# A change to a kernel

A Trainium2 kernel in raw Bass. Each change is traced through the code before it is run; then its result is given, and at the end why.

## The inputs

The reference program's inputs, by name, type and shape:

~~~text
L0_attn_x: float32 [16, 256, 256]
L0_attn_W_q: float32 [256, 256]
L0_attn_W_kv: float32 [256, 256]
L0_attn_W_o: float32 [256, 256]
L0_ffn_select_weight: float32 [8, 256, 8]
L0_ffn_select_mean_diff: float32 [8, 256]
L0_ffn_imp_center: float32 [8]
L0_ffn_imp_slope: float32 [8]
L0_ffn_lora_update: float32 [8, 256, 8]
L0_ffn_lora_degen: float32 [8, 256, 8]
L0_ffn_bias_w: float32 [8, 256]
L0_ffn_debias_w: float32 [8, 256]
L1_attn_W_qkv: float32 [768, 256]
L1_attn_W_o: float32 [256, 256]
L1_ffn_W_fc: float32 [1024, 256]
L1_ffn_W_proj: float32 [256, 1024]
~~~

## The kernel

This version passes the check below. Parts that the changes do not touch are left out, as marked.

~~~python
from contextlib import ExitStack
import numpy as np
import concourse.bass as bass
from concourse import mybir
F32 = mybir.dt.float32
BF16 = mybir.dt.bfloat16
F32R = mybir.dt.float32r
ALU = mybir.AluOpType
ACT = mybir.ActivationFunctionType
AX = mybir.AxisListType
P = 128
BATCHES, T, D = 16, 256, 256
SIDES = T // P
CH = D // P
HEADS, HD = 16, 16
BINS = HD // 2
EXPERTS, SEL, RANK = 8, 8, 8
HIDDEN = 1024
HCH = HIDDEN // P
GROUP = 64
PARTS = 6
STACK = PARTS * HD
UNITS = HEADS * SIDES
GCOLS = EXPERTS * SEL + EXPERTS + EXPERTS * RANK
G_M, G_U = EXPERTS * SEL, EXPERTS * SEL + EXPERTS
MIX = EXPERTS * RANK + EXPERTS
LN_EPS = 1e-5
RMS_EPS = float(np.finfo(np.float32).eps)
HALF_UP = 0.5 * (1 + 2.0 ** -8)
def shape_constants():
    ident = np.eye(P)
    upto = np.triu(np.ones((P, P)))
    below = np.triu(np.ones((P, P)), 1)
    n = np.arange(HD)[:, None]
    k = np.arange(1, BINS)[None, :]
    angle = 2 * np.pi * n * k / HD
    fwd = np.zeros((HD, 2, BINS))
    fwd[:, 0, 0] = 1
    fwd[:, 1, 0] = (-1.0) ** n[:, 0]
    fwd[:, 0, 1:] = np.sqrt(2) * np.cos(angle)
    fwd[:, 1, 1:] = -np.sqrt(2) * np.sin(angle)
    fwd /= np.sqrt(HD)
    inv = np.zeros((HD, 2, BINS))
    inv[:, 0, 0] = 1
    inv[:, 1, 0] = (-1.0) ** n[:, 0]
    inv[:, 0, 1:] = np.cos(angle)
    inv[:, 1, 1:] = -np.sin(angle)
    inv /= HD
    out = [ident, upto, below, np.tile(np.arange(EXPERTS, 0, -1.0), (P, 1))]
    for m in (fwd, inv):
        full = np.zeros((HEADS, HD, 2, HEADS, BINS))
        for h in range(HEADS):
            full[h, :, :, h, :] = m
        full = full.reshape(CH, P, D)
        out += [full[c] for c in range(CH)]
    return np.concatenate(out, axis=1).astype(np.float32)
CONST_COLS = 3 * P + EXPERTS
DFT_COLS = 2 * CH * D
LAG = dict(p=0, a=1, g=2, b=3, e=4, c=5)
ORDER = (
    "e_score_0 a_xt g_x1t e_score_1 c_x3t e_score_2 g_gate a_proj_0 c_hid_0 e_score_3 e_score_4 a_proj_1 "
    "e_out_0 e_score_5 e_score_6 b_stack_0 b_stack_1 c_hid_1 e_score_7 g_mixt e_score_8 b_stack_2 "
    "b_stack_3 g_mix b_stack_4 b_stack_5 b_stack_6 b_stack_7 e_out_1 b_max_0 b_max_1 g_x2t e_score_9 "
    "b_max_2 e_score_10 c_hid_2 b_max_3 e_score_11 g_qkv_0 e_score_12 b_max_4 b_max_5 e_out_2 e_score_13 "
    "b_max_6 e_score_14 c_hid_3 e_score_15 b_max_7 b_max_8 a_cum e_out_3 b_max_9 b_max_10 g_qkv_1 "
    "e_outt_0 b_max_11 e_outt_1 b_max_12 g_qkv_2 b_max_13 e_ont b_max_14 a_prt b_max_15 e_wo b_maxt_t "
    "c_ms a_attn c_y "
    "b_keep e_exp_0 a_xt_sb g_x1t_sb c_x3t_sb e_exp_1 e_exp_2 a_proj_sb_0 b_v c_relu_0 e_exp_3 g_exp "
    "e_exp_4 a_proj_sb_1 c_hi_0 a_squares e_exp_5 e_exp_6 b_stack_sb_0 b_stack_sb_1 g_mixt_sb e_exp_7 "
    "b_stack_sb_2 b_stack_sb_3 b_stack_sb_4 b_stack_sb_5 b_stack_sb_6 b_stack_sb_7 c_hsq_0 c_relu_1 "
    "e_exp_8 g_x2t_sb e_exp_9 e_exp_10 c_hi_1 c_hsq_1 e_exp_11 c_relu_2 e_exp_12 e_exp_13 g_qkv_sb_0 "
    "e_exp_14 e_exp_15 c_hi_2 c_hsq_2 c_relu_3 g_qkv_sb_1 c_hi_3 c_hsq_3 e_ont_sb g_qkv_sb_2 a_prt_sb "
    "a_xt_lo g_gate1_0 c_x3t_lo g_gate1_1 g_gate1_2 g_gate1_3 g_gate1_4 b_split_q_0 g_gate1_5 b_split_q_1 "
    "g_gate2_0 g_gate2_1 b_split_q_2 g_gate2_2 b_split_q_3 g_gate2_3 b_split_k_0 g_gate2_4 a_sums "
    "g_gate2_5 g_gate2_6 g_gate2_7 b_split_k_1 b_split_k_2 b_split_k_3 e_out_sb_0 g_res2 g_bn g_mean "
    "g_norm2 b_max_read_0 b_max_read_1 g_x2t_lo e_out_sb_1 b_max_read_2 b_max_read_3 a_spectra_0 "
    "b_max_read_4 b_max_read_5 a_spectra_1 b_max_read_6 e_out_sb_2 b_max_read_7 b_max_read_8 a_cross "
    "b_max_read_9 e_out_sb_3 b_max_read_10 a_products_0 e_outt_den_0 a_products_1 b_max_read_11 "
    "e_outt_norm_0 e_outt_den_1 e_outt_norm_1 b_max_read_12 b_max_read_13 b_max_read_14 b_max_read_15 "
    "b_maxt_0 b_maxt_1 b_maxt_sb e_res c_ms_read e_bn e_mean a_res1 a_bn a_mean e_norm a_norm1 c_res c_bn "
    "c_mean "
    "c_h_0 c_lo_0 a_root_0 a_root_1 g_pow2 a_root_2 c_h_1 a_root_3 c_add_1 c_lo_1 c_h_2 c_add_2 c_lo_2 "
    "c_h_3 c_add_3 c_lo_3 c_hsum e_pow a_pow1 c_rms c_pow c_norm "
    "p_load g_write b_rows g_read c_store "
).split()
PER = dict(
    x_in=16, qkv_out=16, pos_in=16, max_in=32, y_out=16,
    xt_ready=1, proj_ready=2, proj_sb=2, cum_ready=1, prt_ready=1, attn_ready=1, x1t_ready=1, gate_ready=1,
    mixt_ready=1, ffn_ready=1, x2t_ready=1, qkv_ready=3,
    xt_sb=1, squares=1, prt_sb=1, x1t_sb=1, x1_sq=2, gate_exp=1, mixt_sb=1, x2t_sb=1, qkv_sb=3,
    norm_ss=2, crossed=3, norm_rs=4, spectra=2, products=2, a_pow=1, a_var=2, a_moments=2, a_eps=1, g_pow=1, g_var=2, g_moments=2, g_eps=1, x1_done=2, gate_arg=1, mix_done=1,
    gate_read=1, attn_read=1, ffn_read=2, x2_done=2,
    xb_copied=1, gate_step=15, q_rest=2, k_rest=2, max_hi=1, den_done=2, q_part=2, k_part=2, q_stack=3, k_stack=2, v_ready=1, split_read=1,
    stackt_ready=8, stackt_sb=8, max_ready=16, max_read=16, maxt_split=1, maxt_ready=1, maxt_sb=1,
    score_ready=16, probs=16, out_ready=4, out_sb=4, outt_ready=2, outt_norm=2, ont_ready=1,
    ont_sb=1, wo_ready=1, wo_read=1, e_var=2, e_moments=2, e_eps=1, e_pow=1, x3_done=2, c_res_done=2,
    x3t_ready=1, xt_lo=1, x2t_lo=1, x3t_sb=1, x3t_lo=1, hi_done=4, lo_done=4, hid_ready=4, relu_done=4, h_done=4, hsq_done=4, hsum_done=4, ms_ready=1,
    ms_read=1, rms_pow=1, y_ready=1, c_var=2, c_moments=2, c_eps=1, c_pow=1, y_done=2,
)
def mega_kernel(nc, x, wq, wkv, woT, selw, mT, center, slope, updT, dgn, bias_w, debT, qkvT, wo1T,
                wfc, wproj, const, out):
    scratch = nc.dram_tensor("qkv_scratch", [2, T * 3 * D], F32).ap()
    with ExitStack() as ctx:
        def sb(name, shape, dt=F32):
            return ctx.enter_context(nc.sbuf_tensor(name, shape, dt))
        def bank(name):
            return ctx.enter_context(nc.psum_tensor(name, [P, 512], F32))
        cst = sb("cst", [P, CONST_COLS])
        ident = cst[:, 0:P]
        masks = {"upto": cst[:, P:2 * P], "below": cst[:, 2 * P:3 * P]}
        desc = cst[:, CONST_COLS - EXPERTS:CONST_COLS]
        identb = sb("identb", [P, P], BF16)
        w_spec = sb("w_spec", [P, CH, 2 * D], F32R)
        w_spec_lo = sb("w_spec_lo", [P, CH, 2 * D], F32R)
        w_unspec = sb("w_unspec", [P, CH, D])
        g_w = sb("g_w", [P, CH, GCOLS])
        deb_sb = sb("deb_sb", [P, CH, EXPERTS])
        g_bias = sb("g_bias", [P, GCOLS])
        center_sb = sb("center_sb", [P, EXPERTS])
# ... lines 120 to 129 left out
        ones = sb("ones", [P, P])
        minus_half = sb("minus_half", [P, 2 * UNITS])
        xa = [sb(f"xa{k}", [P, SIDES, D]) for k in range(2)]
        xT = sb("xT", [P, SIDES, CH, P], F32R)
        xT_lo = sb("xT_lo", [P, SIDES, CH, P], F32R)
        raw_spec = sb("raw_spec", [P, SIDES, 512])
        ss = sb("ss", [P, SIDES, 32])
        rn = sb("rn", [P, SIDES, 32])
        spec = sb("spec", [P, SIDES, 2, 2, P])
        prod = sb("prod", [P, SIDES, 2, P])
        sta = sb("sta", [P, SIDES, 6])
        mva = sb("mva", [P, SIDES, 2])
        vea = sb("vea", [P, SIDES])
        rsa = sb("rsa", [P, SIDES])
        x1 = [sb(f"x1{k}", [P, SIDES, D]) for k in range(2)]
        stg = sb("stg", [P, SIDES, 6])
        mvg = sb("mvg", [P, SIDES, 2])
        veg = sb("veg", [P, SIDES])
        rsg = sb("rsg", [P, SIDES])
        x1T = sb("x1T", [P, SIDES, CH, P])
# ... lines 150 to 196 left out
        tern_q = pt[:, 1].rearrange("p j s n -> p (j s n)")
        tern_n = k_st[:].rearrange("p u a b -> p (u a b)")[:, 0:HCH * D]
        tern_b = q_st[:].rearrange("p u a b -> p (u a b)")[:, 0:HCH * D]
        g_prod = on[:].rearrange("p s h d -> p (s h d)")[:, 0:CH * GCOLS].rearrange("p (c n) -> p c n", c=CH)
        w_qkv_in = (x3[0], x3[1], y)
        dfts = qkv[:].rearrange("p s n -> p (s n)")[:, 0:DFT_COLS]
        dft = dfts[:, 0:CH * D].rearrange("p (c m) -> p c m", c=CH)
        idft = dfts[:, CH * D:].rearrange("p (c m) -> p c m", c=CH)
        prodT = raw_spec[:, 1, :]
        onT = oS[:, 0:2, :].rearrange("p g n -> p (g n)")
        pA = [bank("pA0"), bank("pA1")]
        pC = bank("pC")
        pB = [bank("pB0"), bank("pB1")]
        pS = [bank("pS0"), bank("pS1")]
        pO = bank("pO")
        pBb = [b[:, :].bitcast(BF16) for b in pB]
        S = {n: ctx.enter_context(nc.semaphore(n)) for n in PER}
        dft_in = ctx.enter_context(nc.semaphore("dft_in"))
        w_in = ctx.enter_context(nc.semaphore("w_in"))
        mix_zeros = ctx.enter_context(nc.semaphore("mix_zeros"))
        tern_in = ctx.enter_context(nc.semaphore("tern_in"))
        prep_dve = ctx.enter_context(nc.semaphore("prep_dve"))
        prep_pe = ctx.enter_context(nc.semaphore("prep_pe"))
        prep_ready = ctx.enter_context(nc.semaphore("prep_ready"))
        tern_used = ctx.enter_context(nc.semaphore("tern_used"))
        carrier = ctx.enter_context(nc.semaphore("carrier"))
        tern_read = ctx.enter_context(nc.semaphore("tern_read"))
        ones_ready = ctx.enter_context(nc.semaphore("ones_ready"))
        pool_const = ctx.enter_context(nc.semaphore("pool_const"))
        def nth(i, per, n):
            return i * per + n
        def has(i, back=1):
            return not isinstance(i, int) or i >= back
        def before(i, per, n=None, back=1):
            return i * per + ((per if n is None else n) - back * per)
        def apart(eng):
            eng.sem_inc(carrier, 1)
        def turns(eng, steps, ahead=()):
            def turn(t, odd):
                for name in ORDER:
                    lag = LAG[name[0]]
                    if isinstance(t, int) and not 0 <= t - lag < BATCHES:
                        continue
                    if name in steps:
                        if isinstance(t, int) and (t, name) in ahead:
                            ahead[t, name]()
                        steps[name](t - lag, (odd + lag) % 2)
# ... lines 244 to 281 left out
            def load_w_proj():
                sp.wait_ge(tern_used, 1)
                sp.dma_start(tern_w.rearrange("p (c n) -> p c n", c=CH),
                             wproj.rearrange("(c p) n -> p c n", p=P)).then_inc(tern_in, 16)
            def p_load(i, k):
                if has(i, 2):
                    sp.wait_ge(S["attn_read"], before(i, PER["attn_read"], back=2))
                apart(sp)
                if has(i):
                    sp.wait_ge(S["x_in"], before(i, PER["x_in"]))
                apart(sp)
                sp.dma_start(xa[k][:], x[i].rearrange("(p s) d -> p s d", s=SIDES)).then_inc(S["x_in"], 16)
            def g_write(i, k):
                sp.wait_ge(S["qkv_sb"], nth(i, PER["qkv_sb"], 3))
                apart(sp)
                if has(i):
                    sp.wait_ge(S["pos_in"], before(i, PER["pos_in"]))
                apart(sp)
                sp.dma_start(scratch[0].rearrange("(p n) -> p n", p=P),
                             qkv[:].rearrange("p s n -> p (s n)")).then_inc(S["qkv_out"], 16)
# ... lines 302 to 316 left out
            def b_rows(i, k):
                sp.wait_ge(S["maxt_sb"], nth(i, PER["maxt_sb"], 1))
                apart(sp)
                if has(i, 2):
                    sp.wait_ge(S["score_ready"], before(i, PER["score_ready"], back=2))
                apart(sp)
                for t in range(2):
                    sp.dma_start(qT[k][STACK + t:STACK + t + 1, :], nmaxT[UNITS * t:UNITS * (t + 1), :]
                                 ).then_inc(S["max_in"], 16)
            def c_store(i, k):
                sp.wait_ge(S["y_done"], nth(i, PER["y_done"], 2))
                apart(sp)
                sp.dma_start(out[i].rearrange("(p s) d -> p s d", s=SIDES), y[:]).then_inc(S["y_out"], 16)
# ... lines 330 to 333 left out
        def _(pe):
# ... lines 335 to 346 left out
            def gate_terms():
                pe.wait_ge(prep_ready, 3)
                for c in range(CH):
                    ins = pe.matmul(pO[:, 0:GCOLS], ones[:], g_prod[:, c, :], start=(c == 0), stop=(c == CH - 1))
                ins.then_inc(prep_pe, 1)
# ... lines 352 to 362 left out
            def before_2():
                pe.wait_ge(w_in, 16 * 12)
                gate_terms()
                ternary_columns(0)
            def before_3():
                ternary_columns(1)
            def before_4():
                pe.wait_ge(ones_ready, 4)
                pe.wait_ge(tern_read, 8)
            def four_transposes(dst, src, rows=P):
                for s in range(SIDES):
                    for c in range(CH):
                        ins = pe.transpose(dst[:, (s * CH + c) * P:(s * CH + c + 1) * P],
                                           src[:, s, c * P:(c + 1) * P], ident)
                return ins
            def a_xt(i, k):
                pe.wait_ge(S["x_in"], nth(i, PER["x_in"], 16))
                if has(i):
                    pe.wait_ge(S["attn_read"], before(i, PER["attn_read"]))
                four_transposes(pA[0], xa[k]).then_inc(S["xt_ready"], 1)
            def three_passes(dst, parts, w_hi, w_lo, first=True, last=True):
                passes = ((parts[0], w_hi), (parts[0], w_lo), (parts[1], w_hi))
                for n, (part, w) in enumerate(passes):
                    ins = pe.matmul(dst, part, w, start=(first and n == 0), stop=(last and n == 2))
                return ins
            def a_proj(i, s):
                if s:
                    pe.wait_ge(S["proj_sb"], nth(i, PER["proj_sb"], 1))
                else:
                    pe.wait_ge(S["xt_lo"], nth(i, PER["xt_lo"], 1))
                for c in range(CH):
                    ins = three_passes(pA[0][:], (xT[:, s, c, :], xT_lo[:, s, c, :]), w_spec[:, c], w_spec_lo[:, c],
                                       first=(c == 0), last=(c == CH - 1))
                ins.then_inc(S["proj_ready"], 1)
            def a_cum(i, k):
                pe.wait_ge(S["spectra"], nth(i, PER["spectra"], 2))
                for s in range(SIDES):
                    for r in range(SIDES):
                        mask = masks["upto" if r <= s else "below"]
                        ins = pe.matmul(pA[0][:, s * D:(s + 1) * D], mask, spec[:, r, :, 1, :],
                                        start=(r == 0), stop=(r == SIDES - 1))
                ins.then_inc(S["cum_ready"], 1)
            def a_prt(i, k):
                pe.wait_ge(S["products"], nth(i, PER["products"], 2))
                four_transposes(pA[0], prod[:].rearrange("p s c n -> p s (c n)")).then_inc(S["prt_ready"], 1)
            def a_attn(i, k):
                pe.wait_ge(S["prt_sb"], nth(i, PER["prt_sb"], 1))
                for s in range(SIDES):
                    for c in range(CH):
                        ins = pe.matmul(pA[0][:, s * D:(s + 1) * D], prodT[:, (s * CH + c) * P:(s * CH + c + 1) * P], w_unspec[:, c, :],
                                        start=(c == 0), stop=(c == CH - 1))
                ins.then_inc(S["attn_ready"], 1)
            def g_x1t(i, k):
                pe.wait_ge(S["x1_done"], nth(i, PER["x1_done"], 2))
                if has(i):
                    pe.wait_ge(S["qkv_sb"], before(i, PER["qkv_sb"]))
                four_transposes(pA[1], x1[k]).then_inc(S["x1t_ready"], 1)
            def g_gate(i, k):
                pe.wait_ge(S["x1t_sb"], nth(i, PER["x1t_sb"], 1))
                for s in range(SIDES):
                    for c in range(CH):
                        ins = pe.matmul(pA[1][:, s * GCOLS:(s + 1) * GCOLS], x1T[:, s, c, :], g_w[:, c, :],
                                        start=(c == 0), stop=(c == CH - 1))
                ins.then_inc(S["gate_ready"], 1)
            def g_mixt(i, k):
                pe.wait_ge(S["mix_done"], nth(i, PER["mix_done"], 1))
                for s in range(SIDES):
                    ins = pe.transpose(pA[1][:, s * P:(s + 1) * P], mix[:, s, :], ident)
                ins.then_inc(S["mixt_ready"], 1)
            def g_mix(i, k):
                pe.wait_ge(S["mixt_sb"], nth(i, PER["mixt_sb"], 1))
                for s in range(SIDES):
                    ins = pe.matmul(pA[1][:, s * D:(s + 1) * D], mixT[:, s, :], mix_w[:], start=True, stop=True)
                ins.then_inc(S["ffn_ready"], 1)
            def g_x2t(i, k):
                pe.wait_ge(S["x2_done"], nth(i, PER["x2_done"], 2))
                four_transposes(pA[1], x2).then_inc(S["x2t_ready"], 1)
            def g_qkv(i, n):
                if n:
# ... lines 442 to 471 left out
            def b_max(i, k, h):
                if h == 0:
                    pe.wait_ge(S["stackt_sb"], nth(i, PER["stackt_sb"], 8))
                elif h >= 2:
                    pe.wait_ge(S["max_read"], nth(i, PER["max_read"], h - 1))
                for s in range(SIDES):
                    u = h * SIDES + s
                    ins = pe.matmul(pB[h % 2][:, s * T:(s + 1) * T], qT[k][0:STACK, u * P:(u + 1) * P],
                                    kT[k][0:STACK, h * T:(h + 1) * T], start=True, stop=True)
                ins.then_inc(S["max_ready"], 1)
            def b_maxt_t(i, k):
                pe.wait_ge(S["maxt_split"], nth(i, PER["maxt_split"], 1))
                apart(pe)
                pe.transpose(pBb[0][0:2 * UNITS, 0:P], nmax_s[:].rearrange("p a u -> p (a u)"),
                             identb[:]).then_inc(S["maxt_ready"], 1)
# ... lines 487 to 518 left out
            def e_outt(i, s):
                if s == 0:
                    pe.wait_ge(S["out_sb"], nth(i, PER["out_sb"], 4))
                pe.wait_ge(S["probs"], nth(i, PER["probs"], HEADS - 1 + s))
                for g in range(4):
                    ins = pe.transpose(pS[s][:, g * P:(g + 1) * P], oS[:, g, s * P:(s + 1) * P], ident)
                ins.then_inc(S["outt_ready"], 1)
            def e_ont(i, k):
                pe.wait_ge(S["outt_norm"], nth(i, PER["outt_norm"], 2))
                four_transposes(pO, on[:].rearrange("p s h d -> p s (h d)")).then_inc(S["ont_ready"], 1)
            def e_wo(i, k):
                pe.wait_ge(S["ont_sb"], nth(i, PER["ont_sb"], 1))
                for s in range(SIDES):
                    for c in range(CH):
                        ins = pe.matmul(pS[0][:, s * D:(s + 1) * D], onT[:, (s * CH + c) * P:(s * CH + c + 1) * P], w_o1[:, c, :],
                                        start=(c == 0), stop=(c == CH - 1))
                ins.then_inc(S["wo_ready"], 1)
            def c_x3t(i, k):
                pe.wait_ge(S["x3_done"], nth(i, PER["x3_done"], 2))
                if has(i):
                    pe.wait_ge(S["c_res_done"], before(i, PER["c_res_done"]))
                for s in range(SIDES):
                    for c in range(CH):
                        ins = pe.transpose(pC[:, (c * SIDES + s) * P:(c * SIDES + s + 1) * P],
                                           x3[k][:, s, c * P:(c + 1) * P], ident)
                ins.then_inc(S["x3t_ready"], 1)
# ... lines 545 to 557 left out
            def c_ms(i, k):
                pe.wait_ge(S["hsum_done"], nth(i, PER["hsum_done"], 4))
                pe.wait_ge(S["relu_done"], nth(i, PER["relu_done"], 4))
                for s in range(SIDES):
                    ins = pe.matmul(pC[:, s:s + 1], hsum[:, s * P:(s + 1) * P], ones[:, 0:1],
                                    start=True, stop=True)
                ins.then_inc(S["ms_ready"], 1)
# ... lines 565 to 595 left out
            def ternary_columns(w):
                for r in range(4):
                    act.wait_ge(prep_pe, 4 + 4 * w + r)
                    for q in range(4):
                        a, b = divmod(4 * r + q, CH) if w == 0 else divmod(4 * r + q, HCH)
                        dst = w1T[:, b, a * P:(a + 1) * P] if w == 0 else w2T[:, b, a * P:(a + 1) * P]
                        ins = act.copy(dst, pS[r % 2][:, q * P:(q + 1) * P])
                    ins.then_inc(tern_read, 1)
            def before_2():
                ternary_columns(0)
            def before_3():
                ternary_columns(1)
            def flat(v):
                return v.rearrange("p s c n -> p (s c n)")
            def a_xt_sb(i, k):
                act.wait_ge(S["xt_ready"], nth(i, PER["xt_ready"], 1))
                act.copy(flat(xT[:]), pA[0][:]).then_inc(S["xt_sb"], 1)
            def a_proj_sb(i, s):
                act.wait_ge(S["proj_ready"], nth(i, PER["proj_ready"], s + 1))
                if s == 0:
                    if has(i):
                        act.wait_ge(S["attn_ready"], before(i, PER["attn_ready"]))
                act.copy(raw_spec[:, s, :], pA[0][:]).then_inc(S["proj_sb"], 1)
            def a_squares(i, k):
                act.wait_ge(S["proj_sb"], nth(i, PER["proj_sb"], 2))
                if has(i):
                    act.wait_ge(S["prt_ready"], before(i, PER["prt_ready"]))
                act.activation(spec[:].rearrange("p s a b n -> p (s a b n)"), raw_spec[:].rearrange("p s n -> p (s n)"),
                               ACT.Square).then_inc(S["squares"], 1)
            def a_prt_sb(i, k):
                act.wait_ge(S["prt_ready"], nth(i, PER["prt_ready"], 1))
                act.copy(prodT, pA[0][:]).then_inc(S["prt_sb"], 1)
# ... lines 628 to 639 left out
            def g_exp(i, k):
                act.wait_ge(S["gate_arg"], nth(i, PER["gate_arg"], 1))
                act.activation(gt[:, 5].rearrange("p s e -> p (s e)"), gt[:, 4].rearrange("p s e -> p (s e)"),
                               ACT.Exp, scale=-1.0).then_inc(S["gate_exp"], 1)
            def g_mixt_sb(i, k):
                act.wait_ge(S["mixt_ready"], nth(i, PER["mixt_ready"], 1))
                act.copy(mixT[:].rearrange("p s n -> p (s n)"), pA[1][:, 0:SIDES * P]
                         ).then_inc(S["mixt_sb"], 1)
            def g_x2t_sb(i, k):
                act.wait_ge(S["x2t_ready"], nth(i, PER["x2t_ready"], 1))
                act.copy(flat(xgT[:]), pA[1][:]).then_inc(S["x2t_sb"], 1)
# ... lines 651 to 660 left out
            def b_keep(i, k):
                act.wait_ge(S["x2_done"], nth(i, PER["x2_done"], 2))
                if has(i, 2):
                    act.wait_ge(S["wo_read"], before(i, PER["wo_read"], back=2))
                act.copy(xb[k][:].rearrange("p s n -> p (s n)"), x2[:].rearrange("p s n -> p (s n)")
                         ).then_inc(S["xb_copied"], 1)
            def b_v(i, k):
                act.wait_ge(S["pos_in"], nth(i, PER["pos_in"], 16))
                if has(i, 2):
                    act.wait_ge(S["out_ready"], before(i, PER["out_ready"], back=2))
                act.copy(v_ext[k][:, :, 0:HD], pos[:, 2].rearrange("p (u d) -> p u d", d=HD)
                         ).then_inc(S["v_ready"], 1)
            def b_stack_sb(i, k, g):
                act.wait_ge(S["stackt_ready"], nth(i, PER["stackt_ready"], g + 1))
                if g == 0:
                    if has(i, 2):
                        act.wait_ge(S["score_ready"], before(i, PER["score_ready"], back=2))
                dst = qT[k] if g < 4 else kT[k]
                act.copy(dst[0:STACK, (g % 4) * 1024:(g % 4 + 1) * 1024],
                         pBb[g % 2][0:STACK, :]).then_inc(S["stackt_sb"], 1)
# ... lines 681 to 690 left out
            def e_ont_sb(i, k):
                act.wait_ge(S["ont_ready"], nth(i, PER["ont_ready"], 1))
                act.copy(onT, pO[:]).then_inc(S["ont_sb"], 1)
            def c_x3t_sb(i, k):
                act.wait_ge(S["x3t_ready"], nth(i, PER["x3t_ready"], 1))
                act.copy(x3T[:], pC[:]).then_inc(S["x3t_sb"], 1)
# ... lines 697 to 718 left out
            def c_hi(i, g):
                act.wait_ge(S["h_done"], nth(i, PER["h_done"], g + 1))
                if g == 0:
                    if has(i):
                        act.wait_ge(S["y_ready"], before(i, PER["y_ready"]))
                act.copy(hid[:, 2 * g:2 * g + 2].rearrange("p c n -> p (c n)"), hr[:, g % 2, :]
                         ).then_inc(S["hi_done"], 1)
# ... lines 726 to 742 left out
        def _(dve):
            count = [0]
            def prep(ins):
                count[0] += 1
                ins.then_inc(prep_dve, 1)
                dve.wait_ge(prep_dve, count[0])
# ... lines 749 to 760 left out
                def wide(v):
                    return v.rearrange("p (g a) -> p g a", a=1).broadcast_to([P, HCH * D // GROUP, GROUP])
# ... lines 763 to 805 left out
            def quantise_w_fc():
                dve.wait_ge(tern_in, 16)
                ternary()
                dve.sem_inc(prep_ready, 1)
            def before_2():
                dve.wait_ge(prep_pe, 3)
                prep(dve.tensor_copy(g_bias[:], pO[:, 0:GCOLS]))
                dve.sem_inc(prep_ready, 1)
            def quantise_w_proj():
                dve.wait_ge(tern_in, 32)
                dve.wait_ge(prep_pe, 3 + 4)
                ternary()
                dve.sem_inc(prep_ready, 1)
            def bn(r, st, done):
                for s in range(SIDES):
                    dve.bn_stats(st[:, s, :], r[:, s, :]).then_inc(done, 1)
            def mean(mv, st, done):
                apart(dve)
                for s in range(SIDES):
                    dve.bn_aggr(mv[:, s, :], st[:, s, :]).then_inc(done, 1)
            def norm(r, mv, rs, done):
                for s in range(SIDES):
                    dve.tensor_scalar(r[:, s, :], r[:, s, :], mv[:, s, 0:1], rs[:, s:s + 1],
                                      ALU.subtract, ALU.mult).then_inc(done, 1)
            def flat(v):
                return v.rearrange("p s c n -> p (s c n)")
            def over(v, n):
                return v.rearrange("p s (e a) -> p s e a", a=1).broadcast_to([P, SIDES, EXPERTS, n])
            def both(v):
                return v.rearrange("p (a e) -> p a e", a=1).broadcast_to([P, SIDES, EXPERTS])
            def each(v):
                return v.rearrange("p (s a) -> p s a", a=1).broadcast_to([P, SIDES, EXPERTS])
            def tail(v):
                return v.rearrange("p s (h k) -> p s h k", k=BINS)[:, :, :, 1:]
            def a_xt_lo(i, k):
                dve.wait_ge(S["xt_sb"], nth(i, PER["xt_sb"], 1))
                dve.tensor_tensor(flat(xT_lo[:]), pA[0][:], flat(xT[:]).bitcast(F32), ALU.subtract
                                  ).then_inc(S["xt_lo"], 1)
            def a_sums(i, k):
                dve.wait_ge(S["squares"], nth(i, PER["squares"], 1))
                for s in range(SIDES):
                    v = spec[:, s].rearrange("p c q (h k) -> p (q h) c k", k=BINS)
                    dve.tensor_reduce(ss[:, s, :], v, AX.XY, ALU.add).then_inc(S["norm_ss"], 1)
            def a_spectra(i, s):
                dve.wait_ge(S["norm_rs"], nth(i, PER["norm_rs"], 2 * s + 2))
                dve.tensor_tensor(
                    spec[:, s].rearrange("p c q (h k) -> p c (q h) k", k=BINS),
                    raw_spec[:, s, :].rearrange("p (c m k) -> p c m k", c=2, k=BINS),
                    rn[:, s, :].rearrange("p (a m b) -> p a m b", a=1, b=1).broadcast_to([P, 2, 32, BINS]),
                    ALU.mult).then_inc(S["spectra"], 1)
            cross = raw_spec[:, 0, :].rearrange("p (s c n) -> p s c n", s=SIDES, c=2)
            def a_cross(i, k):
                dve.wait_ge(S["cum_ready"], nth(i, PER["cum_ready"], 1))
                dve.wait_ge(S["spectra"], nth(i, PER["spectra"], 2))
                cum = pA[0][:].rearrange("p (s c n) -> p s c n", s=SIDES, c=2)
                dve.tensor_tensor(prod[:], spec[:, :, :, 0, :], cum, ALU.mult).then_inc(S["crossed"], 1)
                dve.tensor_tensor(cross[:, :, 0], spec[:, :, 0, 0, :], cum[:, :, 1, :], ALU.mult
                                  ).then_inc(S["crossed"], 1)
                dve.tensor_tensor(cross[:, :, 1], spec[:, :, 1, 0, :], cum[:, :, 0, :], ALU.mult
                                  ).then_inc(S["crossed"], 1)
            def a_products(i, n):
                if n == 0:
                    dve.wait_ge(S["crossed"], nth(i, PER["crossed"], 3))
                    dve.tensor_tensor(tail(prod[:, :, 0]), tail(prod[:, :, 0]), tail(prod[:, :, 1]),
                                      ALU.subtract).then_inc(S["products"], 1)
                else:
                    dve.wait_ge(S["products"], nth(i, PER["products"], 1))
                    dve.tensor_tensor(tail(prod[:, :, 1]), tail(cross[:, :, 0]), tail(cross[:, :, 1]),
                                      ALU.add).then_inc(S["products"], 1)
            def a_res1(i, k):
                dve.wait_ge(S["attn_ready"], nth(i, PER["attn_ready"], 1))
                if has(i, 2):
                    dve.wait_ge(S["ffn_read"], before(i, PER["ffn_read"], back=2))
                dve.tensor_tensor(x1[k][:].rearrange("p s n -> p (s n)"), xa[k][:].rearrange("p s n -> p (s n)"),
                                  pA[0][:], ALU.add).then_inc(S["attn_read"], 1)
            def a_bn(i, k):
                dve.wait_ge(S["attn_read"], nth(i, PER["attn_read"], 1))
                bn(x1[k], sta, S["a_moments"])
            def a_mean(i, k):
                dve.wait_ge(S["a_moments"], nth(i, PER["a_moments"], 2))
                mean(mva, sta, S["a_var"])
            def a_norm1(i, k):
                dve.wait_ge(S["a_pow"], nth(i, PER["a_pow"], 1))
                norm(x1[k], mva, rsa, S["x1_done"])
            low, sel, first = gt[:, 7, 0, 0:SIDES], gt[:, 7, 1, 0:SIDES], gt[:, 8, 0, 0:SIDES]
            def g_gate1(i, n):
                if n == 0:
                    dve.wait_ge(S["gate_ready"], nth(i, PER["gate_ready"], 1))
                    dve.tensor_tensor(f[:], pA[1][:, 0:SIDES * GCOLS].rearrange("p (s n) -> p s n", s=SIDES),
                                      g_bias[:].rearrange("p (a n) -> p a n", a=1).broadcast_to([P, SIDES, GCOLS]),
                                      ALU.subtract).then_inc(S["gate_read"], 1)
                elif n == 1:
                    dve.wait_ge(S["gate_read"], nth(i, PER["gate_read"], 1))
                    dve.wait_ge(S["x1_sq"], nth(i, PER["x1_sq"], 2))
                    dve.tensor_tensor(f2[:], f[:, :, 0:G_M], f[:, :, 0:G_M], ALU.mult).then_inc(S["gate_step"], 1)
                    dve.tensor_tensor(gt[:, 1], f[:, :, G_M:G_U], each(s2[:]), ALU.add).then_inc(S["gate_step"], 1)
                elif n == 2:
                    dve.wait_ge(S["gate_step"], nth(i, PER["gate_step"], 2))
                    dve.tensor_reduce(gt[:, 0], f2[:].rearrange("p s (e k) -> p s e k", k=SEL), AX.X,
                                      ALU.add).then_inc(S["gate_step"], 1)
                    dve.reciprocal(gt[:, 2], gt[:, 1]).then_inc(S["gate_step"], 1)
                elif n == 3:
# ... lines 908 to 916 left out
            def g_gate2(i, n):
                if n == 0:
                    dve.wait_ge(S["gate_exp"], nth(i, PER["gate_exp"], 1))
                    dve.tensor_scalar(gt[:, 6], gt[:, 5], 1.0, None, ALU.add).then_inc(S["gate_step"], 1)
                elif n == 1:
                    dve.wait_ge(S["gate_step"], nth(i, PER["gate_step"], 7))
# ... lines 923 to 927 left out
                elif n == 3:
                    dve.wait_ge(S["gate_step"], nth(i, PER["gate_step"], 10))
                    dve.tensor_tensor(gt[:, 9], gt[:, 9], both(desc), ALU.mult).then_inc(S["gate_step"], 1)
                    dve.tensor_scalar(two_less[:], sel, -1.0, 2.0, ALU.mult, ALU.add).then_inc(S["gate_step"], 1)
                elif n == 4:
                    dve.wait_ge(S["gate_step"], nth(i, PER["gate_step"], 12))
# ... lines 934 to 948 left out
            def g_res2(i, k):
                dve.wait_ge(S["ffn_ready"], nth(i, PER["ffn_ready"], 1))
                dve.wait_ge(S["x1_sq"], nth(i, PER["x1_sq"], 2))
                if has(i):
                    dve.wait_ge(S["xb_copied"], before(i, PER["xb_copied"]))
                for s in range(SIDES):
                    dve.scalar_tensor_tensor(x2[:, s, :], x1[k][:, s, :], two_less[:, s:s + 1],
                                             pA[1][:, s * D:(s + 1) * D], ALU.mult, ALU.add
                                             ).then_inc(S["ffn_read"], 1)
            def g_bn(i, k):
                dve.wait_ge(S["ffn_read"], nth(i, PER["ffn_read"], 2))
                bn(x2, stg, S["g_moments"])
            def g_mean(i, k):
                dve.wait_ge(S["g_moments"], nth(i, PER["g_moments"], 2))
                mean(mvg, stg, S["g_var"])
            def g_norm2(i, k):
                dve.wait_ge(S["g_pow"], nth(i, PER["g_pow"], 1))
                norm(x2, mvg, rsg, S["x2_done"])
            def g_x2t_lo(i, k):
                dve.wait_ge(S["x2t_sb"], nth(i, PER["x2t_sb"], 1))
                dve.tensor_tensor(flat(xgT_lo[:]), pA[1][:], flat(xgT[:]).bitcast(F32), ALU.subtract
                                  ).then_inc(S["x2t_lo"], 1)
            rest_u = rest[:].rearrange("p (u d) -> p u d", d=HD)
            def b_split_q(i, n):
# ... lines 973 to 987 left out
                else:
                    dve.wait_ge(S["q_part"], nth(i, PER["q_part"], 1))
                    dve.tensor_tensor(q_st[:, :, 5], rest_u, q_st[:, :, 3], ALU.subtract).then_inc(S["q_part"], 1)
                    dve.tensor_copy(q_st[:, :, 4], q_st[:, :, 3]).then_inc(S["q_stack"], 1)
            def b_split_k(i, n):
# ... lines 993 to 1007 left out
                else:
                    dve.wait_ge(S["k_part"], nth(i, PER["k_part"], 1))
                    dve.tensor_tensor(k_st[:, :, 2], rest_u, k_st[:, :, 1], ALU.subtract).then_inc(S["k_part"], 1)
                    dve.tensor_copy(k_st[:, :, 3:5], k_st[:, :, 0:2]).then_inc(S["k_stack"], 1)
            def b_max_read(i, h):
                dve.wait_ge(S["max_ready"], nth(i, PER["max_ready"], h + 1))
                dve.tensor_reduce(nmax[:, h * SIDES:(h + 1) * SIDES],
                                  pB[h % 2][:].rearrange("p (s k) -> p s k", s=SIDES), AX.X, ALU.max,
                                  negate=True).then_inc(S["max_read"], 1)
            def b_maxt(i, n):
                if n == 0:
                    dve.wait_ge(S["max_read"], nth(i, PER["max_read"], HEADS))
                    dve.tensor_copy(nmax_s[:, 0], nmax[:]).then_inc(S["max_hi"], 1)
                else:
                    dve.wait_ge(S["max_hi"], nth(i, PER["max_hi"], 1))
                    dve.tensor_tensor(nmax_s[:, 1], nmax[:], nmax_s[:, 0], ALU.subtract
                                      ).then_inc(S["maxt_split"], 1)
            def b_maxt_sb(i, k):
                dve.wait_ge(S["maxt_ready"], nth(i, PER["maxt_ready"], 1))
                if has(i):
                    dve.wait_ge(S["max_in"], before(i, PER["max_in"]))
                dve.tensor_copy(nmaxT[:], pBb[0][0:2 * UNITS, 0:P]).then_inc(S["maxt_sb"], 1)
            def e_out_sb(i, g):
                dve.wait_ge(S["out_ready"], nth(i, PER["out_ready"], g + 1))
                if g == 0:
                    if has(i):
                        dve.wait_ge(S["outt_ready"], before(i, PER["outt_ready"]))
                dve.tensor_copy(oS[:, g, :], pO[:, (g % 2) * T:(g % 2 + 1) * T]).then_inc(S["out_sb"], 1)
            def e_outt_den(i, s):
                dve.wait_ge(S["outt_ready"], nth(i, PER["outt_ready"], s + 1))
                dve.reciprocal(rden[:, s, :], pS[s][:].rearrange("p (h d) -> p h d", d=2 * HD)[:, :, HD]
                               ).then_inc(S["den_done"], 1)
            def e_outt_norm(i, s):
                dve.wait_ge(S["den_done"], nth(i, PER["den_done"], s + 1))
                dve.tensor_tensor(on[:, s], pS[s][:].rearrange("p (h d) -> p h d", d=2 * HD)[:, :, 0:HD],
                                  rden[:, s, :].rearrange("p (h a) -> p h a", a=1)
                                  .broadcast_to([P, HEADS, HD]), ALU.mult).then_inc(S["outt_norm"], 1)
            def e_res(i, k):
                dve.wait_ge(S["wo_ready"], nth(i, PER["wo_ready"], 1))
                dve.wait_ge(S["xb_copied"], nth(i, PER["xb_copied"], 1))
                if has(i, 2):
                    dve.wait_ge(S["x3t_ready"], before(i, PER["x3t_ready"], back=2))
                dve.tensor_tensor(x3[k][:].rearrange("p s n -> p (s n)"), xb[k][:].rearrange("p s n -> p (s n)"),
                                  pS[0][:], ALU.add).then_inc(S["wo_read"], 1)
            def e_bn(i, k):
                dve.wait_ge(S["wo_read"], nth(i, PER["wo_read"], 1))
                bn(x3[k], stb, S["e_moments"])
            def e_mean(i, k):
                dve.wait_ge(S["e_moments"], nth(i, PER["e_moments"], 2))
                mean(mvb, stb, S["e_var"])
            def e_norm(i, k):
                dve.wait_ge(S["e_pow"], nth(i, PER["e_pow"], 1))
                norm(x3[k], mvb, rsb, S["x3_done"])
            def c_x3t_lo(i, k):
                dve.wait_ge(S["x3t_sb"], nth(i, PER["x3t_sb"], 1))
                dve.tensor_tensor(x3T_lo[:], pC[:], x3T[:].bitcast(F32), ALU.subtract).then_inc(S["x3t_lo"], 1)
            def c_ms_read(i, k):
                dve.wait_ge(S["ms_ready"], nth(i, PER["ms_ready"], 1))
                dve.tensor_scalar(ms[:], pC[:, 0:SIDES], 1.0 / HIDDEN, RMS_EPS, ALU.mult, ALU.add
                                  ).then_inc(S["ms_read"], 1)
            def c_res(i, k):
                dve.wait_ge(S["rms_pow"], nth(i, PER["rms_pow"], 1))
                dve.wait_ge(S["y_ready"], nth(i, PER["y_ready"], 1))
                if has(i):
                    dve.wait_ge(S["y_out"], before(i, PER["y_out"]))
                for s in range(SIDES):
                    dve.scalar_tensor_tensor(y[:, s, :], pC[:, s * D:(s + 1) * D], rms[:, s:s + 1],
                                             x3[k][:, s, :], ALU.mult, ALU.add).then_inc(S["c_res_done"], 1)
            def c_bn(i, k):
                dve.wait_ge(S["c_res_done"], nth(i, PER["c_res_done"], SIDES))
                bn(y, stc, S["c_moments"])
            def c_mean(i, k):
                dve.wait_ge(S["c_moments"], nth(i, PER["c_moments"], 2))
                mean(mvc, stc, S["c_var"])
            steps = dict(a_xt_lo=a_xt_lo, a_sums=a_sums, a_cross=a_cross, a_res1=a_res1, a_bn=a_bn, a_mean=a_mean,
                         a_norm1=a_norm1, g_res2=g_res2, g_bn=g_bn, g_mean=g_mean, g_norm2=g_norm2,
                         g_x2t_lo=g_x2t_lo, b_maxt_sb=b_maxt_sb, e_res=e_res, e_bn=e_bn, e_mean=e_mean,
                         e_norm=e_norm, c_x3t_lo=c_x3t_lo, c_ms_read=c_ms_read, c_res=c_res, c_bn=c_bn,
                         c_mean=c_mean)
            for n in range(2):
                steps[f"a_spectra_{n}"] = lambda i, k, n=n: a_spectra(i, n)
                steps[f"a_products_{n}"] = lambda i, k, n=n: a_products(i, n)
                steps[f"b_maxt_{n}"] = lambda i, k, n=n: b_maxt(i, n)
                steps[f"e_outt_den_{n}"] = lambda i, k, n=n: e_outt_den(i, n)
# ... lines 1092 to 1105 left out
        def _(pool):
# ... lines 1107 to 1114 left out
            def plus_eps(ve, mv, done):
                pool.tensor_scalar(ve[:].rearrange("p (s a) -> p s a", a=1), mv[:, :, 1:2],
                                   LN_EPS, None, ALU.add).then_inc(done, 1)
            def root(rs, ve, done):
                pool.tensor_tensor(rs[:], ve[:], minus_half[:, 0:SIDES], ALU.pow).then_inc(done, 1)
            def a_root(i, n):
                if n % 2 == 0:
                    pool.wait_ge(S["norm_ss"], nth(i, PER["norm_ss"], n // 2 + 1))
                if n == 0:
                    if has(i):
                        pool.wait_ge(S["spectra"], before(i, PER["spectra"]))
                at = slice(16 * n, 16 * (n + 1))
                pool.tensor_tensor(rn[:].rearrange("p s m -> p (s m)")[:, at],
                                   ss[:].rearrange("p s m -> p (s m)")[:, at],
                                   minus_half[:, at], ALU.pow).then_inc(S["norm_rs"], 1)
            def a_pow1(i, k):
                pool.wait_ge(S["a_var"], nth(i, PER["a_var"], 2))
                apart(pool)
                plus_eps(vea, mva, S["a_eps"])
                pool.wait_ge(S["a_eps"], nth(i, PER["a_eps"], 1))
                root(rsa, vea, S["a_pow"])
            def g_pow2(i, k):
                pool.wait_ge(S["g_var"], nth(i, PER["g_var"], 2))
                apart(pool)
                plus_eps(veg, mvg, S["g_eps"])
                pool.wait_ge(S["g_eps"], nth(i, PER["g_eps"], 1))
                root(rsg, veg, S["g_pow"])
            def e_pow(i, k):
                pool.wait_ge(S["e_var"], nth(i, PER["e_var"], 2))
                apart(pool)
                plus_eps(veb, mvb, S["e_eps"])
                pool.wait_ge(S["e_eps"], nth(i, PER["e_eps"], 1))
                root(rsb, veb, S["e_pow"])
            def c_h(i, g):
                pool.wait_ge(S["relu_done"], nth(i, PER["relu_done"], g + 1))
                pool.tensor_tensor(hr[:, g % 2, :], hr[:, g % 2, :], hr[:, g % 2, :],
                                   ALU.mult).then_inc(S["h_done"], 1)
            def c_add(i, g):
                pool.wait_ge(S["hsq_done"], nth(i, PER["hsq_done"], g + 1))
                pool.tensor_tensor(hsum[:], hsum[:], hsq[:], ALU.add).then_inc(S["hsum_done"], 1)
            def c_hsum(i, k):
                pool.wait_ge(S["hsum_done"], nth(i, PER["hsum_done"], 3))
                pool.tensor_tensor(hsum[:, 0:T], hsum[:, 0:T], hsum[:, T:], ALU.add).then_inc(S["hsum_done"], 1)
            def c_rms(i, k):
                pool.wait_ge(S["ms_read"], nth(i, PER["ms_read"], 1))
                pool.tensor_tensor(rms[:], ms[:], minus_half[:, 0:SIDES], ALU.pow).then_inc(S["rms_pow"], 1)
            def c_norm(i, k):
                pool.wait_ge(S["c_pow"], nth(i, PER["c_pow"], 1))
                apart(pool)
                for s in range(SIDES):
                    pool.tensor_scalar(y[:, s, :], y[:, s, :], mvc[:, s, 0:1], rsc[:, s:s + 1],
                                       ALU.subtract, ALU.mult).then_inc(S["y_done"], 1)
            def c_lo(i, g):
                pool.wait_ge(S["hi_done"], nth(i, PER["hi_done"], g + 1))
                pool.tensor_tensor(hid_lo[:, 2 * g:2 * g + 2].rearrange("p c n -> p (c n)"), hr[:, g % 2, :],
                                   hid[:, 2 * g:2 * g + 2].rearrange("p c n -> p (c n)").bitcast(F32),
                                   ALU.subtract).then_inc(S["lo_done"], 1)
            def c_pow(i, k):
                pool.wait_ge(S["c_var"], nth(i, PER["c_var"], 2))
                apart(pool)
                plus_eps(vec_, mvc, S["c_eps"])
                pool.wait_ge(S["c_eps"], nth(i, PER["c_eps"], 1))
                root(rsc, vec_, S["c_pow"])
            steps = dict(a_pow1=a_pow1, g_pow2=g_pow2, e_pow=e_pow, c_hsum=c_hsum, c_rms=c_rms, c_pow=c_pow, c_norm=c_norm)
            for n in range(4):
                steps[f"a_root_{n}"] = lambda i, k, n=n: a_root(i, n)
                steps[f"c_h_{n}"] = lambda i, k, n=n: c_h(i, n)
                steps[f"c_lo_{n}"] = lambda i, k, n=n: c_lo(i, n)
                if n:
                    steps[f"c_add_{n}"] = lambda i, k, n=n: c_add(i, n)
            turns(pool, steps)
def kernel(**inputs):
    import concourse.bacc as _bacc
    from concourse import mybir as _mybir
    from concourse.bass_utils import run_bass_kernel_spmd as _run
    def rows(a, axes, shape):
        return np.ascontiguousarray(np.transpose(np.asarray(a), axes).reshape(shape))
# ... lines 1192 to 1213 left out
    args = [nc.dram_tensor(n, a.shape, _mybir.dt.from_np(a.dtype), kind="ExternalInput").ap()
            for n, a in arrays.items()]
    args.append(nc.dram_tensor("out_y", (BATCHES, T, D), _mybir.dt.float32, kind="ExternalOutput").ap())
# ... lines 1217 to 1220 left out
~~~

## The check

Each version is built for the chip and then run in the instruction-level simulator with its race detector on. The run must end, and the outputs must be finite and agree with the reference within bounds. A version can fail by a data race, a semaphore race, a deadlock, NaN or inf, wrong values, a read of memory that it has not written, or a refusal by the build. The simulator fills memory that was never written with NaN and refuses most reads of bytes that still belong to an earlier tile.

## Change 1, to the kernel above

~~~diff
--- before.py
+++ after.py
@@ -30,7 +30,6 @@
 def shape_constants():
     ident = np.eye(P)
     upto = np.triu(np.ones((P, P)))
-    below = np.triu(np.ones((P, P)), 1)
     n = np.arange(HD)[:, None]
     k = np.arange(1, BINS)[None, :]
     angle = 2 * np.pi * n * k / HD
@@ -46,7 +45,7 @@
     inv[:, 0, 1:] = np.cos(angle)
     inv[:, 1, 1:] = -np.sin(angle)
     inv /= HD
-    out = [ident, upto, below, np.tile(np.arange(EXPERTS, 0, -1.0), (P, 1))]
+    out = [ident, upto, np.tile(np.arange(EXPERTS, 0, -1.0), (P, 1))]
     for m in (fwd, inv):
         full = np.zeros((HEADS, HD, 2, HEADS, BINS))
         for h in range(HEADS):
@@ -54,7 +53,7 @@
         full = full.reshape(CH, P, D)
         out += [full[c] for c in range(CH)]
     return np.concatenate(out, axis=1).astype(np.float32)
-CONST_COLS = 3 * P + EXPERTS
+CONST_COLS = 2 * P + EXPERTS
 DFT_COLS = 2 * CH * D
 LAG = dict(p=0, a=1, g=2, b=3, e=4, c=5)
 ORDER = (
@@ -74,18 +73,18 @@
     "g_gate2_0 g_gate2_1 b_split_q_2 g_gate2_2 b_split_q_3 g_gate2_3 b_split_k_0 g_gate2_4 a_sums "
     "g_gate2_5 g_gate2_6 g_gate2_7 b_split_k_1 b_split_k_2 b_split_k_3 e_out_sb_0 g_res2 g_bn g_mean "
     "g_norm2 b_max_read_0 b_max_read_1 g_x2t_lo e_out_sb_1 b_max_read_2 b_max_read_3 a_spectra_0 "
-    "b_max_read_4 b_max_read_5 a_spectra_1 b_max_read_6 e_out_sb_2 b_max_read_7 b_max_read_8 a_cross "
+    "b_max_read_4 b_max_read_5 a_spectra_1 b_max_read_6 e_out_sb_2 b_max_read_7 b_max_read_8 a_cum0 a_cross "
     "b_max_read_9 e_out_sb_3 b_max_read_10 a_products_0 e_outt_den_0 a_products_1 b_max_read_11 "
     "e_outt_norm_0 e_outt_den_1 e_outt_norm_1 b_max_read_12 b_max_read_13 b_max_read_14 b_max_read_15 "
     "b_maxt_0 b_maxt_1 b_maxt_sb e_res c_ms_read e_bn e_mean a_res1 a_bn a_mean e_norm a_norm1 c_res c_bn "
     "c_mean "
     "c_h_0 c_lo_0 a_root_0 a_root_1 g_pow2 a_root_2 c_h_1 a_root_3 c_add_1 c_lo_1 c_h_2 c_add_2 c_lo_2 "
-    "c_h_3 c_add_3 c_lo_3 c_hsum e_pow a_pow1 c_rms c_pow c_norm "
+    "a_pair c_h_3 c_add_3 c_lo_3 c_hsum e_pow a_pow1 c_rms c_pow c_norm "
     "p_load g_write b_rows g_read c_store "
 ).split()
 PER = dict(
     x_in=16, qkv_out=16, pos_in=16, max_in=32, y_out=16,
-    xt_ready=1, proj_ready=2, proj_sb=2, cum_ready=1, prt_ready=1, attn_ready=1, x1t_ready=1, gate_ready=1,
+    xt_ready=1, proj_ready=2, proj_sb=2, pair_sum=1, cum_ready=1, cum0=1, prt_ready=1, attn_ready=1, x1t_ready=1, gate_ready=1,
     mixt_ready=1, ffn_ready=1, x2t_ready=1, qkv_ready=3,
     xt_sb=1, squares=1, prt_sb=1, x1t_sb=1, x1_sq=2, gate_exp=1, mixt_sb=1, x2t_sb=1, qkv_sb=3,
     norm_ss=2, crossed=3, norm_rs=4, spectra=2, products=2, a_pow=1, a_var=2, a_moments=2, a_eps=1, g_pow=1, g_var=2, g_moments=2, g_eps=1, x1_done=2, gate_arg=1, mix_done=1,
@@ -107,7 +106,7 @@
             return ctx.enter_context(nc.psum_tensor(name, [P, 512], F32))
         cst = sb("cst", [P, CONST_COLS])
         ident = cst[:, 0:P]
-        masks = {"upto": cst[:, P:2 * P], "below": cst[:, 2 * P:3 * P]}
+        upto = cst[:, P:2 * P]
         desc = cst[:, CONST_COLS - EXPERTS:CONST_COLS]
         identb = sb("identb", [P, P], BF16)
         w_spec = sb("w_spec", [P, CH, 2 * D], F32R)
@@ -203,6 +202,7 @@
         dft = dfts[:, 0:CH * D].rearrange("p (c m) -> p c m", c=CH)
         idft = dfts[:, CH * D:].rearrange("p (c m) -> p c m", c=CH)
         prodT = raw_spec[:, 1, :]
+        pair = raw_spec[:, 0, 0:D].rearrange("p (c n) -> p c n", c=2)
         onT = oS[:, 0:2, :].rearrange("p g n -> p (g n)")
         pA = [bank("pA0"), bank("pA1")]
         pC = bank("pC")
@@ -395,13 +395,8 @@
                                        first=(c == 0), last=(c == CH - 1))
                 ins.then_inc(S["proj_ready"], 1)
             def a_cum(i, k):
-                pe.wait_ge(S["spectra"], nth(i, PER["spectra"], 2))
-                for s in range(SIDES):
-                    for r in range(SIDES):
-                        mask = masks["upto" if r <= s else "below"]
-                        ins = pe.matmul(pA[0][:, s * D:(s + 1) * D], mask, spec[:, r, :, 1, :],
-                                        start=(r == 0), stop=(r == SIDES - 1))
-                ins.then_inc(S["cum_ready"], 1)
+                pe.wait_ge(S["pair_sum"], nth(i, PER["pair_sum"], 1))
+                pe.matmul(pA[0][:, D:2 * D], upto, pair, start=True, stop=True).then_inc(S["cum_ready"], 1)
             def a_prt(i, k):
                 pe.wait_ge(S["products"], nth(i, PER["products"], 2))
                 four_transposes(pA[0], prod[:].rearrange("p s c n -> p s (c n)")).then_inc(S["prt_ready"], 1)
@@ -854,9 +849,14 @@
                     rn[:, s, :].rearrange("p (a m b) -> p a m b", a=1, b=1).broadcast_to([P, 2, 32, BINS]),
                     ALU.mult).then_inc(S["spectra"], 1)
             cross = raw_spec[:, 0, :].rearrange("p (s c n) -> p s c n", s=SIDES, c=2)
-            def a_cross(i, k):
+            def a_cum0(i, k):
                 dve.wait_ge(S["cum_ready"], nth(i, PER["cum_ready"], 1))
                 dve.wait_ge(S["spectra"], nth(i, PER["spectra"], 2))
+                dve.tensor_tensor(pA[0][:, 0:D].rearrange("p (c n) -> p c n", c=2),
+                                  pA[0][:, D:2 * D].rearrange("p (c n) -> p c n", c=2), spec[:, 1, :, 1, :],
+                                  ALU.subtract).then_inc(S["cum0"], 1)
+            def a_cross(i, k):
+                dve.wait_ge(S["cum0"], nth(i, PER["cum0"], 1))
                 cum = pA[0][:].rearrange("p (s c n) -> p s c n", s=SIDES, c=2)
                 dve.tensor_tensor(prod[:], spec[:, :, :, 0, :], cum, ALU.mult).then_inc(S["crossed"], 1)
                 dve.tensor_tensor(cross[:, :, 0], spec[:, :, 0, 0, :], cum[:, :, 1, :], ALU.mult
@@ -1079,7 +1079,7 @@
             def c_mean(i, k):
                 dve.wait_ge(S["c_moments"], nth(i, PER["c_moments"], 2))
                 mean(mvc, stc, S["c_var"])
-            steps = dict(a_xt_lo=a_xt_lo, a_sums=a_sums, a_cross=a_cross, a_res1=a_res1, a_bn=a_bn, a_mean=a_mean,
+            steps = dict(a_xt_lo=a_xt_lo, a_sums=a_sums, a_cum0=a_cum0, a_cross=a_cross, a_res1=a_res1, a_bn=a_bn, a_mean=a_mean,
                          a_norm1=a_norm1, g_res2=g_res2, g_bn=g_bn, g_mean=g_mean, g_norm2=g_norm2,
                          g_x2t_lo=g_x2t_lo, b_maxt_sb=b_maxt_sb, e_res=e_res, e_bn=e_bn, e_mean=e_mean,
                          e_norm=e_norm, c_x3t_lo=c_x3t_lo, c_ms_read=c_ms_read, c_res=c_res, c_bn=c_bn,
@@ -1127,6 +1127,12 @@
                 pool.tensor_tensor(rn[:].rearrange("p s m -> p (s m)")[:, at],
                                    ss[:].rearrange("p s m -> p (s m)")[:, at],
                                    minus_half[:, at], ALU.pow).then_inc(S["norm_rs"], 1)
+            def a_pair(i, k):
+                pool.wait_ge(S["spectra"], nth(i, PER["spectra"], 2))
+                if has(i):
+                    pool.wait_ge(S["cum_ready"], before(i, PER["cum_ready"]))
+                pool.tensor_tensor(pair, spec[:, 0, :, 1, :], spec[:, 1, :, 1, :], ALU.add
+                                   ).then_inc(S["pair_sum"], 1)
             def a_pow1(i, k):
                 pool.wait_ge(S["a_var"], nth(i, PER["a_var"], 2))
                 apart(pool)
@@ -1175,7 +1181,7 @@
                 plus_eps(vec_, mvc, S["c_eps"])
                 pool.wait_ge(S["c_eps"], nth(i, PER["c_eps"], 1))
                 root(rsc, vec_, S["c_pow"])
-            steps = dict(a_pow1=a_pow1, g_pow2=g_pow2, e_pow=e_pow, c_hsum=c_hsum, c_rms=c_rms, c_pow=c_pow, c_norm=c_norm)
+            steps = dict(a_pair=a_pair, a_pow1=a_pow1, g_pow2=g_pow2, e_pow=e_pow, c_hsum=c_hsum, c_rms=c_rms, c_pow=c_pow, c_norm=c_norm)
             for n in range(4):
                 steps[f"a_root_{n}"] = lambda i, k, n=n: a_root(i, n)
                 steps[f"c_h_{n}"] = lambda i, k, n=n: c_h(i, n)
~~~

### Trace

1. The diff, hunk by hunk.
 - `shape_constants`: `below` leaves the host constants; `CONST_COLS` goes from 392 to 264.
 - `ORDER`: `a_cum0` is added before `a_cross`, and `a_pair` between `c_lo_2` and `c_h_3`.
 - `PER`: semaphores `pair_sum=1` and `cum0=1`.
 - `masks` becomes `upto = cst[:, P:2 * P]`.
 - `pair` is a view of `raw_spec[:, 0, 0:D]`, shape [128, 2, 128].
 - `a_cum` (PE): four matmuls into pA0 become one into columns 256:512; the wait moves from `spectra` to `pair_sum`.
 - `a_cum0` (DVE): new, writes pA0 columns 0:256. `a_cross` now waits on `cum0`.
 - `a_pair` (Pool): new, writes `pair` from `spec`. Both step dictionaries grow.

2. Constants. The new list is ident at 0:128, upto at 128:256, desc at 256:264. `desc = cst[:, CONST_COLS - EXPERTS:CONST_COLS]` gives 256:264, and `upto` takes 128:256. The DFT blocks follow at 264. The load lines are left out; the printed widths stay consistent through `CONST_COLS`. SBUF shrinks by 512 bytes per partition.

3. Is the arithmetic the same? `x[i].rearrange("(p s) d -> p s d")` puts token 2p+s at (p, s). The old code gave s=0: upto·spec0 + below·spec1, and s=1: upto·(spec0+spec1). With `lhsT=upto`, output row p sums rows p' ≤ p. The new columns 256:512 hold that sum of `spec[:, 0, :, 1, :] + spec[:, 1, :, 1, :]`, equal to the old s=1. Subtracting `spec[:, 1, :, 1, :]` removes row p of side 1, leaving p' < p, which is `below`. At p=0 the result is spec0, as before. At p=127 side 0 omits only token 255. Rounding is fp32: a subtraction from a sum of at most 256 terms costs an error of the order already present in that sum.

4. Layouts and operands. `cum` views pA0 as (s c n): s=0 at 0:256, s=1 at 256:512, matching both writers. The matmul output is 256 fp32 columns in one bank, and `pair` is F32 like `upto`. `a_cum0` has one PSUM input, one SBUF input and a 4-byte PSUM output; the Trainium skill's PSUM page permits VectorE such writes, and at most one PSUM tensor input. `a_pair` touches only `raw_spec` and `spec`, both SBUF, so Pool never touches PSUM.

5. Are the bytes of `pair` free when Pool writes them? They were written by `a_proj_sb_0`, then read by `a_squares` (ACT) and `a_spectra_0` (DVE). `pool.wait_ge(S["spectra"], nth(i, PER["spectra"], 2))` reaches 2 for i=0, 16 for i=7, 32 for i=15: both spectra instructions are complete, and they follow `norm_rs`, `norm_ss` and `squares`. The previous batch's `cross` shares the bytes; its last reader is `a_products_1`. That feeds `products` → `a_prt` → `prt_sb` → `attn_ready`, and `a_proj_sb_0` of the next batch waits `attn_ready`. The previous PE read is also covered by the `cum_ready` wait at value i.

6. Are the bytes kept until PE has read them? The next writer is `a_cross`, into `cross[:, :, 0]`, all of `raw_spec[:, 0]` with `cross[:, :, 1]`. It waits `cum0` ≥ i+1, which follows `cum_ready` ≥ i+1, carried by the matmul itself. No overwrite precedes the read.

7. `spec` gains a Pool reader. Its next writer is `a_squares` of batch i+1, waiting `prt_ready` of i. That follows `products`, `crossed`, `cum0`, `cum_ready`, `pair_sum`. Closed by `act.wait_ge(S["prt_ready"], before(i, PER["prt_ready"]))`.

8. The pA0 bank. Before `a_cum`, it was last read by `a_proj_sb_1`; `proj_sb`=2 precedes `squares` and hence `pair_sum`. `a_xt_lo` ended before `a_proj_0` began. During `a_cum0` only DVE holds the bank: PE's next pA0 access is `a_prt`, which waits both `products`, issued behind `crossed`=3. ACT next reads after `prt_ready`. No two engines share the bank.
 The written-bits: `start=True` clears them over the bank; DVE does not alter them. Columns 0:256 are then read by DVE, not accumulated on, and `a_prt` transposes overwrite. No matmul adds onto the DVE data.

9. The same-engine pair on DVE. `a_cross` reads what `a_cum0` just wrote. The Trainium skill's vector page says program order alone does not make this safe; `dve.wait_ge(S["cum0"], nth(i, PER["cum0"], 1))` waits on the completion. The `spectra` wait removed from `a_cross` now stands in `a_cum0`, earlier on the same engine. PE's removed `spectra` wait is implied by `pair_sum`.

10. Semaphore races. `pair_sum` has one incrementer, Pool; `cum0` one, DVE. Batch i+1 cannot raise `pair_sum` before `cum_ready` of i. Values run 1 to 16. The count rises by two, to about 116.

11. Does the new PE → Pool dependence close a cycle? In a turn Pool runs `c_h_0 c_lo_0 a_root_0 a_root_1 g_pow2 a_root_2 c_h_1 a_root_3 c_add_1 c_lo_1 c_h_2 c_add_2 c_lo_2 a_pair`. `c_add_2` needs `hsq_done` 3 from ACT `c_hsq_2`, and `c_lo_2` needs `hi_done` 3. On ACT these stand behind `e_exp_15`, `g_qkv_sb_0` and `c_relu_2`. Their PE sources `e_score_15`, `g_qkv_0` and `c_hid_2` all precede `a_cum` in PE's order. `c_hi_2` needs `h_done` 3, Pool's `c_h_2`, ahead of `a_pair`.
 Could `e_exp_15` need `e_out_3`, issued after `a_cum`? Its waits are left out; `e_out_3` consumes the final probabilities, so that dependence would already be circular.

12. DVE in the same turn: `a_spectra_1`, `b_max_read_6`, `e_out_sb_2`, `b_max_read_7`, `b_max_read_8`, `a_cum0`. `b_max_read_8` needs `b_max_8`, ahead of `a_cum` on PE; `b_max_8` needs `max_read` 7, from `b_max_read_6`. `e_out_2` is also earlier. `a_spectra_1` needs `a_root_3`, ahead of `a_pair`. So `a_cum` needs nothing behind `a_cum0`.
 At turn 1 the c, g, b and e steps are absent and Pool runs only roots, `a_pair`, `a_pow1`. At turn 5 every lag is active as above. In the final turns the a steps vanish from all engines together. The body of `turns` is partly left out; the printed filter treats all names with prefix `a` alike.

13. Weighing. No printed path gives a fault. The riskiest new access is Pool's write into the `raw_spec` bytes shared with `cross`; `pool.wait_ge(S["spectra"], ...)` closes its start and the `cum0` wait in `a_cross` its end. The new PE dependence on Pool is the second concern, closed by the order in step 11. Remaining doubt lies in unseen uses of `masks` and unseen waits. A pass is the expected result.

Verdict before the run: it passes the check (chance of passing: 90 in 100).

### Result

The version passed the check.

## Why change 1 passed

A near version was refused by the build:

~~~text
AssertionError: ran out of SBUF while allocating tensor y (dt.float32[128, 2, 256]); need 2048B, have 1592B (base=227752, top=229344)
  line 1223, in kernel: mega_kernel(nc, *args)
  line 194, in mega_kernel: y = sb("y", [P, SIDES, D])
  line 104, in sb: return ctx.enter_context(nc.sbuf_tensor(name, shape, dt))
~~~

From that version to this one:

~~~diff
--- before.py
+++ after.py
@@ -137,5 +137,4 @@
         spec = sb("spec", [P, SIDES, 2, 2, P])
         prod = sb("prod", [P, SIDES, 2, P])
-        pair = sb("pair", [P, 2, P])
         sta = sb("sta", [P, SIDES, 6])
         mva = sb("mva", [P, SIDES, 2])
@@ -204,4 +203,5 @@
         idft = dfts[:, CH * D:].rearrange("p (c m) -> p c m", c=CH)
         prodT = raw_spec[:, 1, :]
+        pair = raw_spec[:, 0, 0:D].rearrange("p (c n) -> p c n", c=2)
         onT = oS[:, 0:2, :].rearrange("p g n -> p (g n)")
         pA = [bank("pA0"), bank("pA1")]
@@ -397,5 +397,5 @@
             def a_cum(i, k):
                 pe.wait_ge(S["pair_sum"], nth(i, PER["pair_sum"], 1))
-                pe.matmul(pA[0][:, D:2 * D], upto, pair[:], start=True, stop=True).then_inc(S["cum_ready"], 1)
+                pe.matmul(pA[0][:, D:2 * D], upto, pair, start=True, stop=True).then_inc(S["cum_ready"], 1)
             def a_prt(i, k):
                 pe.wait_ge(S["products"], nth(i, PER["products"], 2))
@@ -1132,5 +1132,5 @@
                 if has(i):
                     pool.wait_ge(S["cum_ready"], before(i, PER["cum_ready"]))
-                pool.tensor_tensor(pair[:], spec[:, 0, :, 1, :], spec[:, 1, :, 1, :], ALU.add
+                pool.tensor_tensor(pair, spec[:, 0, :, 1, :], spec[:, 1, :, 1, :], ALU.add
                                    ).then_inc(S["pair_sum"], 1)
             def a_pow1(i, k):
~~~

The easiest place to break is `pair`, which is now a view of `raw_spec[:, 0, 0:D]`, bytes that also hold the projection and later `cross`. Three waits, read from the code, keep it right. `pool.wait_ge(S["spectra"], nth(i, PER["spectra"], 2))` holds Pool's write until both `a_spectra` reads are complete. `pe.wait_ge(S["pair_sum"], nth(i, PER["pair_sum"], 1))` holds the matmul until the sum is written. `dve.wait_ge(S["cum0"], nth(i, PER["cum0"], 1))` keeps `a_cross` off those bytes until the matmul has read them, because `cum0` follows `cum_ready`. The sum is unchanged but for fp32 rounding: `upto` over both sides, less side 1's own row, equals the old side 0 result, `upto` over side 0 plus `below` over side 1.

The near version gave `pair` its own tensor, `sb("pair", [P, 2, P])`, 2 x 128 x 4 = 1024 bytes per partition. The smaller `cst` frees only 128 x 4 = 512. The message states the rule: `y` needs 2048 bytes and 1592 remain, 456 short. Dropping that one tensor leaves 2616 at `y`, 568 more than it needs. By the same sums the kernel before the change had 56 spare there. The refused version was not run, so its ordering is untested.

On a chip. No chip run of this version is shown, and a pass in the simulator leaves that open.

The trace in hindsight. The forecast was right. Steps 5 and 6 decided it: they bound the life of `pair` between `spectra` and `cum0`, and the printed waits bear both out. Recounted: `spectra` reaches 2, 16 and 32 for i=0, 7 and 15; the semaphores come to 104 in `PER` plus 12 others, 116; `b_max_8` needs `max_read` 7, which `b_max_read_6` supplies; `cst` shrinks by 512 bytes. Step 11's account of `e_exp_15` rests on left-out waits and an inference from data flow, and step 13 names unseen uses of `masks`. The pass settles both doubts for the simulator. Step 2 gives the net saving but not how little room the kernel had, which the near version's message shows.

To carry over. When a change adds an intermediate to a nearly full SBUF, weigh its bytes per partition against those freed. If it borrows another buffer's bytes instead, check that its write waits for the old readers and that the next writer waits for its reader.
